# A change to a kernel

A Trainium2 kernel in Tile for eight cores. Each change is traced through the code before it is run; then its result is given, and at the end why.

## The inputs

From the reference program:

~~~python
kernel_name = 'mk_sandwich_d1_jaxref_r8_95e8ee'
~~~

The reference program's inputs, by name, type and shape, before any split over the cores:

~~~text
L0_attn_hidden_size: bfloat16 [4, 512, 512]
L0_attn_Wq_c: bfloat16 [192, 512]
L0_attn_bq_c: bfloat16 [192]
L0_attn_Wq_up: bfloat16 [6144, 192]
L0_attn_bq_up: bfloat16 [6144]
L0_attn_Wkv_c: bfloat16 [128, 512]
L0_attn_bkv_c: bfloat16 [128]
L0_attn_Wkv_up: bfloat16 [8192, 64]
L0_attn_bkv_up: bfloat16 [8192]
L0_attn_Wo: bfloat16 [512, 128]
L0_attn_bo: bfloat16 [512]
L0_ffn_w1: bfloat16 [1376, 512]
L0_ffn_w2: bfloat16 [1376, 512]
L0_ffn_w3: bfloat16 [512, 1376]
~~~

## The kernel

This version passes the check below.

~~~python
import contextlib
import numpy as np
import concourse.bass as bass
import concourse.tile as tile
from concourse import mybir
from concourse.masks import make_identity
F32 = mybir.dt.float32
BF16 = mybir.dt.bfloat16
I16 = mybir.dt.int16
I32 = mybir.dt.int32
ALU = mybir.AluOpType
ACT = mybir.ActivationFunctionType
AX = mybir.AxisListType
NF4 = np.array([-1.0, -0.6961928009986877, -0.5250730514526367, -0.39491748809814453, -0.28444138169288635,
                -0.18477343022823334, -0.09105003625154495, 0.0, 0.07958029955625534, 0.16093020141124725,
                0.24611230194568634, 0.33791524171829224, 0.44070982933044434, 0.5626170039176941,
                0.7229568362236023, 1.0], dtype=np.float32)
XS, CS = 32000.0, 16384.0
BOUNDS = ((NF4[:-1] + NF4[1:]) * np.float32(0.5)).astype(np.float32)
STEPS = np.diff(np.rint(NF4.astype(np.float64) * CS))
EPS = 1e-5
SCALE = float(1.0 / np.sqrt(192.0))
ALL8 = ("core_a", "core_b", "hbm")
GROUP = [list(range(8))]
def input_shard_spec():
    return {
        "L0_attn_hidden_size": (("core_a", "core_b"), None, None),
        "L0_attn_Wq_up": (ALL8, None),
        "L0_attn_bq_up": (ALL8,),
        "L0_attn_Wkv_up": (ALL8, None),
        "L0_ffn_w1": (ALL8, None),
        "L0_ffn_w2": (ALL8, None),
        "L0_ffn_w3": (ALL8, None),
    }
def kernel(tc, ins, outs):
    nc = tc.nc
    x_in = ins["L0_attn_hidden_size"]
    wqc, bqc = ins["L0_attn_Wq_c"], ins["L0_attn_bq_c"]
    wqu, bqu = ins["L0_attn_Wq_up"], ins["L0_attn_bq_up"]
    wkc, bkc = ins["L0_attn_Wkv_c"], ins["L0_attn_bkv_c"]
    wku, bku = ins["L0_attn_Wkv_up"], ins["L0_attn_bkv_up"]
    wo, bo = ins["L0_attn_Wo"], ins["L0_attn_bo"]
    w1, w2, w3 = ins["L0_ffn_w1"], ins["L0_ffn_w2"], ins["L0_ffn_w3"]
    out = outs[0]
    with contextlib.ExitStack() as es:
        cst = es.enter_context(tc.sbuf_pool(name="cst", bufs=1))
        wk = es.enter_context(tc.sbuf_pool(name="wk", bufs=2))
        ps_s = es.enter_context(tc.psum_pool(name="ps_s", bufs=2))
        ps_q = es.enter_context(tc.psum_pool(name="ps_q", bufs=1))
        ps_v = es.enter_context(tc.psum_pool(name="ps_v", bufs=1))
        ps_m = es.enter_context(tc.psum_pool(name="ps_m", bufs=1))
        ps_o = es.enter_context(tc.psum_pool(name="ps_o", bufs=1))
        dr = es.enter_context(tc.tile_pool(name="dr", bufs=1, space=bass.MemoryType.DRAM))
        x_sb = cst.tile([128, 4, 512], BF16, name="x_sb")
        xv = x_in[0].rearrange("(t p) d -> p t d", p=128)
        nc.sync.dma_start(out=x_sb[:, 0:2, :], in_=xv[:, 0:2, :])
        wkk = cst.tile([128, 4, 64], BF16, name="wkk")
        wku_h = wku[:, :].rearrange("(h kv r) c -> kv r h c", h=4, kv=2)
        nc.scalar.dma_start(out=wkk[:], in_=wku_h[0])
        wqn = cst.tile([128, 4, 256], BF16, name="wqn")
        wqr = cst.tile([64, 4, 256], BF16, name="wqr")
        nc.vector.memset(wqn[:, :, 192:256], 0.0)
        nc.vector.memset(wqr[:, :, 192:256], 0.0)
        wqu_h = wqu[:, :].rearrange("(h r) c -> r h c", h=4)
        bqu_h = bqu[:].rearrange("(h r o) -> r h o", h=4, o=1)
        nc.sync.dma_start(out=x_sb[:, 2:4, :], in_=xv[:, 2:4, :])
        nc.scalar.dma_start(out=wqn[:, :, 0:192], in_=wqu_h[0:128])
        nc.scalar.dma_start(out=wqr[:, :, 0:192], in_=wqu_h[128:192])
        with nc.allow_non_contiguous_dma(reason="small bias columns"):
            nc.sync.dma_start(out=wqn[:, :, 192:193], in_=bqu_h[0:128])
            nc.sync.dma_start(out=wqr[:, :, 192:193], in_=bqu_h[128:192])
        wkc_sb = cst.tile([128, 512], BF16, name="wkc_sb")
        nc.sync.dma_start(out=wkc_sb[:], in_=wkc[:, :])
        wqc_sb = cst.tile([96, 2, 512], BF16, name="wqc_sb")
        nc.sync.dma_start(out=wqc_sb[:], in_=wqc[:, :].rearrange("(t p) d -> p t d", p=96))
        wa = cst.tile([128, 3, 512], BF16, name="wa")
        nc.vector.memset(wa[:, 2, :], 0.0)
        nc.sync.dma_start(out=wa[:, 0, :], in_=w1[0:128, :])
        nc.sync.dma_start(out=wa[:, 1, :], in_=w2[0:128, :])
        nc.sync.dma_start(out=wa[0:44, 2, :], in_=w1[128:172, :])
        nc.sync.dma_start(out=wa[44:88, 2, :], in_=w2[128:172, :])
        wvv = cst.tile([128, 4, 64], BF16, name="wvv")
        nc.sync.dma_start(out=wvv[:], in_=wku_h[1])
        wb = cst.tile([128, 704], BF16, name="wb")
        nc.vector.memset(wb[:, 640:704], 0.0)
        w3f = w3[:, :].flatten()
        nc.sync.dma_start(out=wb[:, 0:640], in_=w3f[0:81920].rearrange("(p f) -> p f", p=128))
        nc.sync.dma_start(out=wb[0:96, 640:704], in_=w3f[81920:88064].rearrange("(p f) -> p f", p=96))
        bv_sb = cst.tile([32, 128], BF16, name="bv_sb")
        nc.sync.dma_start(out=bv_sb[:], in_=bku[:].rearrange("(h r) -> h r", h=32)[:, 128:256])
        bo_sb = cst.tile([1, 512], BF16, name="bo_sb")
        nc.sync.dma_start(out=bo_sb[:], in_=bo[:].rearrange("(o r) -> o r", o=1))
        wo_sb = cst.tile([128, 4, 128], BF16, name="wo_sb")
        nc.sync.dma_start(out=wo_sb[:], in_=wo[:, :].rearrange("(t p) v -> p t v", p=128))
        ident = cst.tile([128, 128], BF16, name="ident")
        make_identity(nc, ident[:])
        bcol = cst.tile([128, 3], BF16, name="bcol")
        with nc.allow_non_contiguous_dma(reason="small bias columns"):
            nc.gpsimd.dma_start(out=bcol[:, 0:1], in_=bkc[:].rearrange("(p o) -> p o", o=1))
            nc.gpsimd.dma_start(out=bcol[:, 1:2], in_=bqc[0:128].rearrange("(p o) -> p o", o=1))
            nc.gpsimd.dma_start(out=bcol[0:64, 2:3], in_=bqc[128:192].rearrange("(p o) -> p o", o=1))
        own_pe = (nc.tensor.partition_id() % 2) * 256
        own_dve = (nc.vector.partition_id() % 2) * 2
        warm = cst.tile([128, 512], BF16, name="warm")
        nc.vector.memset(warm[:], 0.0)
        eps_t = cst.tile([128, 1], F32, name="eps_t")
        nc.vector.memset(eps_t[:], EPS)
        ones = cst.tile([32, 128], BF16, name="ones")
        nc.vector.memset(ones[:], 1.0)
        kva = cst.tile([128, 4, 65], BF16, name="kva")
        nc.vector.memset(kva[:, :, 64:65], 1.0)
        qc = cst.tile([128, 2, 256], BF16, name="qc")
        nc.vector.memset(qc[64:128, 1, :], 0.0)
        nc.vector.memset(qc[64:65, 1, :], 1.0)
        xT = cst.tile([128, 4, 4, 128], BF16, name="xT")
        mm = cst.tile([128, 2, 512], BF16, name="mm")
        em = [cst.tile([128, 8, 512], BF16, name=f"em{i}") for i in range(2)]
        mv_ = cst.tile([128, 256], BF16, name="mv_")
        ev = cst.tile([128, 8, 256], BF16, name="ev")
        wkT = cst.tile([128, 4, 128], BF16, name="wkT")
        wqT = cst.tile([128, 4, 192], BF16, name="wqT")
        bcolf = cst.tile([128, 3], F32, name="bcolf")
        kvT = cst.tile([128, 512], BF16, name="kvT")
        scr = cst.tile([128, 1], F32, name="scr")
        def warm_up(n):
            pw = ps_o.tile([128, 512], F32, name="pw", tag="o")
            for i in range(n):
                nc.tensor.matmul(out=pw[:], lhsT=warm[:, 0:128], rhs=warm[:], start=(i == 0), stop=(i == n - 1))
        def transposes(srcs, pool=ps_m, tag="m"):
            pt = pool.tile([128, 1024], BF16, name="pt", tag=tag)
            off = 0
            for s in srcs:
                k, m = s.shape
                nc.tensor.transpose(pt[0:m, off:off + k], s, ident[0:k, 0:k])
                off += k
            return pt
        def means(srcs):
            n = len(srcs)
            mv = wk.tile([128, n, 2], F32, name="mv", tag=f"mv{n}")
            for i, src in enumerate(srcs):
                st = wk.tile([128, 6], F32, name="st", tag=f"st{i}")
                nc.vector.bn_stats(out=st[:], in_=src)
                nc.vector.bn_aggr(out=mv[:, i, :], in_=st[:])
            return mv
        def stats(src):
            mv = means([src])
            v = wk.tile([128, 1], F32, name="v")
            nc.vector.tensor_scalar(out=v[:], in0=mv[:, :, 1], scalar1=EPS, scalar2=None, op0=ALU.add)
            hv = wk.tile([128, 1], F32, name="hv")
            yi = wk.tile([128, 1], I32, name="yi")
            nc.vector.tensor_scalar(out=yi[:], in0=v[:].bitcast(I32), scalar1=-0.5, scalar2=float(0x5F3759DF), op0=ALU.mult, op1=ALU.add)
            nc.vector.tensor_scalar(out=hv[:], in0=v[:], scalar1=-0.5, scalar2=None, op0=ALU.mult)
            y = yi[:].bitcast(F32)
            rs = wk.tile([128, 1], F32, name="rs")
            sq = wk.tile([128, 1], F32, name="sq")
            for it in range(2):
                nc.vector.scalar_tensor_tensor(out=sq[:], in0=y, scalar=y, in1=hv[:], op0=ALU.mult, op1=ALU.mult)
                nc.vector.scalar_tensor_tensor(out=rs[:], in0=sq[:], scalar=1.5, in1=y, op0=ALU.add, op1=ALU.mult)
                y = rs[:]
            return mv, rs
        def stats_sqrt(srcs):
            n = len(srcs)
            mv = means(srcs)
            sd = wk.tile([128, n], F32, name="sd", tag=f"sd{n}")
            nc.scalar.activation(out=sd[:], in_=mv[:, :, 1], func=ACT.Sqrt, bias=eps_t[:])
            rs = wk.tile([128, n], F32, name="rs", tag=f"rs{n}s")
            nc.vector.reciprocal(out=rs[:], in_=sd[:])
            return mv, rs
        def normalize(dst, src, mv, rs, i):
            nc.vector.tensor_scalar(out=dst, in0=src, scalar1=mv[:, i, 0:1], scalar2=rs[:, i:i + 1],
                                    op0=ALU.subtract, op1=ALU.mult)
        END = 1e9
        m12 = cst.tile([128, 8, 172], BF16, name="m12")
        m3 = cst.tile([128, 704], BF16, name="m3")
        e12 = cst.tile([128, 8, 8, 172], BF16, name="e12")
        e3 = cst.tile([128, 8, 704], BF16, name="e3")
        am, xx = {}, {}
        wsrc = [wa[:].rearrange("p a (b k) -> p (a b) k", k=64), wb[:].rearrange("p (b k) -> p b k", k=64)]
        def nf4_scale(i):
            src = wsrc[i]
            nb = src.shape[1]
            am[i] = cst.tile([128, nb], F32, name=f"am{i}")
            for b0 in range(0, nb, 8):
                b1 = min(nb, b0 + 8)
                nc.vector.tensor_reduce(out=am[i][:, b0:b1], in_=src[:, b0:b1], axis=AX.X, op=ALU.max, apply_absolute_value=True)
            rc = cst.tile([128, nb], F32, name=f"rc{i}")
            nc.vector.tensor_scalar(out=rc[:], in0=am[i][:], scalar1=1.2e-38, scalar2=None, op0=ALU.max)
            nc.vector.reciprocal(out=rc[:], in_=rc[:])
            nc.vector.tensor_scalar(out=am[i][:], in0=am[i][:], scalar1=1.0 / CS, scalar2=None, op0=ALU.mult)
            xx[i] = cst.tile([128, nb, 64], F32, name=f"xx{i}")
            nc.gpsimd.tensor_tensor(out=xx[i][:], in0=src, in1=rc[:].unsqueeze(2).to_broadcast([128, nb, 64]), op=ALU.mult)
        def nf4(i, pool_levels, finish):
            nb = wsrc[i].shape[1]
            n = nb * 64
            xi = cst.tile([128, n], I16, name=f"xi{i}")
            nc.vector.tensor_scalar(out=xi[:], in0=xx[i][:].rearrange("p b k -> p (b k)"), scalar1=XS, scalar2=None, op0=ALU.mult)
            yield 60 + n // 2
            acs, late = {}, None
            for k in sorted(range(15), key=lambda k: k not in pool_levels[:2]):
                w = "p" if k in pool_levels else "d"
                first = w not in acs
                if first:
                    acs[w] = z = cst.tile([128, n], I16, name=f"ac{i}{w}")
                else:
                    z = wk.tile([128, n], I16, name="zz", tag=f"zz{i}{w}")
                up = k >= 7
                nc.vector.tensor_scalar(out=z[:], in0=xi[:], scalar1=float(BOUNDS[k]) * XS, scalar2=float(STEPS[k]) * (1 if up else -1),
                                        op0=ALU.is_gt if up else ALU.is_le, op1=ALU.mult)
                yield 70 + n // 4
                if late is not None:
                    nc.vector.tensor_tensor(out=acs["d"][:], in0=acs["d"][:], in1=late[:], op=ALU.add)
                    late = None
                    yield 70 + n // 2
                if not first:
                    if w == "p":
                        nc.gpsimd.tensor_tensor(out=acs[w][:], in0=acs[w][:], in1=z[:], op=ALU.add)
                    else:
                        late = z
            if late is not None:
                nc.vector.tensor_tensor(out=acs["d"][:], in0=acs["d"][:], in1=late[:], op=ALU.add)
                yield 70 + n // 2
            nc.vector.tensor_tensor(out=acs["d"][:], in0=acs["d"][:], in1=acs["p"][:], op=ALU.add)
            yield 70 + n // 2
            d = cst.tile([128, nb, 64], BF16, name=f"dq{i}")
            nc.vector.tensor_tensor(out=d[:], in0=acs["d"][:].rearrange("p (b k) -> p b k", k=64),
                                    in1=am[i][:].unsqueeze(2).to_broadcast([128, nb, 64]), op=ALU.mult)
            yield END
            yield from finish(d)
        PEE, ACTE, DVEE = mybir.EngineType.PE, mybir.EngineType.Activation, mybir.EngineType.DVE
        with tc.manual_schedule(engines={PEE, ACTE, DVEE}):
            warm_up(10)
            mv, rs = stats_sqrt([x_sb[:, t, :] for t in range(4)])
            for p in range(2):
                pm = (ps_v if p == 0 else ps_q).tile([128, 2, 2, 128], F32, name="pm", tag="v" if p == 0 else "q")
                for k in range(2):
                    for i in range(2):
                        nc.tensor.matmul(out=pm[:, k, i, 0:64], lhsT=wqn[:, 2 * p + i, 128 * k:128 * k + 128], rhs=wkk[:, 2 * p + i, :], start=True, stop=True)
                for k in range(2):
                    for i in range(2):
                        nc.tensor.matmul(out=pm[:, k, i, 64:128], lhsT=wqr[:, 2 * p + i, 128 * k:128 * k + 128], rhs=ident[0:64, 0:64], start=True, stop=True)
                nc.scalar.copy(out=mm[:, p, :], in_=pm[:].rearrange("p k i c -> p (k i c)"))
            ptk = transposes([wkc_sb[:, 128 * c:128 * c + 128] for c in range(4)])
            nc.scalar.copy(out=wkT[:].rearrange("p c k -> p (c k)"), in_=ptk[:, 0:512])
            xns = []
            for t in range(4):
                xn = wk.tile([128, 512], BF16, name="xn")
                normalize(xn[:], x_sb[:, t, :], mv, rs, t)
                pt = transposes([xn[:, 128 * c:128 * c + 128] for c in range(4)], ps_s, "s")
                src = pt[:, 0:512].rearrange("p (c k) -> p c k", c=4)
                if t == 0:
                    ptq = transposes([wqc_sb[:, u, 128 * c:128 * c + 128] for c in range(4) for u in range(2)])
                if t == 2:
                    nc.vector.tensor_copy(out=wqT[:].rearrange("p c k -> p (c k)"), in_=ptq[:, 0:768])
                nc.scalar.copy(out=xT[:, :, t, :], in_=src)
            nc.vector.tensor_copy(out=bcolf[:, 0:2], in_=bcol[:, 0:2])
            nc.vector.tensor_copy(out=bcolf[0:64, 2:3], in_=bcol[0:64, 2:3])
            nc.scalar.activation(out=scr[:], in_=eps_t[:], func=ACT.Exp)
            ptv = transposes([wvv[:, 2 * i:2 * i + 2, :].rearrange("p a k -> p (a k)") for i in range(2)])
            nc.vector.tensor_copy(out=mv_[:], in_=ptv[:, 0:256])
            pk = ps_v.tile([128, 512], F32, name="pk", tag="v")
            for t in range(3):
                for c in range(4):
                    nc.tensor.matmul(out=pk[:, 128 * t:128 * t + 128], lhsT=wkT[:, c, :], rhs=xT[:, c, t, :], start=(c == 0), stop=(c == 3))
            pq = ps_q.tile([128, 2, 256], F32, name="pq", tag="q")
            for m in range(2):
                n = 128 - 64 * m
                for c in range(4):
                    nc.tensor.matmul(out=pq[0:n, m, :], lhsT=wqT[:, c, 128 * m:128 * m + n],
                                     rhs=xT[:, c].rearrange("p t k -> p (t k)")[:, bass.ds(own_pe, 256)], start=(c == 0), stop=(c == 3))
                nc.vector.tensor_scalar(out=qc[0:n, m, :], in0=pq[0:n, m, :], scalar1=bcolf[0:n, 1 + m:2 + m], scalar2=None, op0=ALU.add)
            for c in range(4):
                nc.tensor.matmul(out=pk[:, 384:512], lhsT=wkT[:, c, :], rhs=xT[:, c, 3, :], start=(c == 0), stop=(c == 3))
            nf4_scale(0)
            nc.scalar.activation(out=kvT[:], in_=pk[:], func=ACT.Identity, bias=bcolf[:, 0:1])
        with tc.collective(replica_groups=GROUP, shared_outs=[em[0][:], ev[:], em[1][:]], sems=3) as cc:
            s0, s1, s2 = cc.sems
            waits = []
            for dst, src, sem in ((em[0], mm[:, 0, :], s0), (em[1], mm[:, 1, :], s1), (ev, mv_[:], s2)):
                waits.append((sem, cc.remote_dma_broadcast_einops(dst[:], src, remote_sem=sem, repeat="R p f -> S p R f"), dst))
            for sem, inc, dst in waits:
                cc.wait_inc(sem, inc, acquire=[dst[:]])
        def finish_w3(d):
            w3d = dr.tile([88064], BF16, name="w3d")
            db = d[:].rearrange("p b k -> p (b k)")
            nc.sync.dma_start(out=w3d[0:81920].rearrange("(p f) -> p f", p=128), in_=db[:, 0:640])
            nc.sync.dma_start(out=w3d[81920:88064].rearrange("(p f) -> p f", p=96), in_=db[0:96, 640:704])
            w3n = cst.tile([64, 1376], BF16, name="w3n")
            nc.sync.dma_start(out=w3n[:], in_=w3d[:].rearrange("(p f) -> p f", p=64))
            yield END
            yield END
            v3 = m3[:].rearrange("p (t d) -> p t d", t=11)
            nc.vector.memset(v3[:, 10, :], 0.0)
            pt = transposes([w3n[:, 128 * t:128 * t + 128] for t in range(10)])
            nc.vector.tensor_copy(out=m3[:, 0:640], in_=pt[:, 0:640])
            pt = transposes([w3n[:, 1280:1376]])
            nc.vector.tensor_copy(out=v3[0:96, 10, :], in_=pt[0:96, 0:64])
            yield END
        def finish_w12(d):
            da = d[:].rearrange("p (a b) k -> p a (b k)", a=3)
            v12 = m12[:].rearrange("p (w c) j -> p w c j", w=2)
            for w in range(2):
                pt = transposes([da[:, w, 128 * c:128 * c + 128] for c in range(4)])
                nc.vector.tensor_copy(out=v12[:, w, :, 0:128], in_=pt[:, 0:512].rearrange("p (c j) -> p c j", c=4))
                yield END
            pt = transposes([da[0:88, 2, 128 * c:128 * c + 128] for c in range(4)])
            nc.vector.tensor_copy(out=v12[:, :, :, 128:172].rearrange("p w c j -> p c w j"),
                                  in_=pt[:, 0:352].rearrange("p (c w j) -> p c w j", c=4, w=2))
            yield END
        def nf4_all():
            yield from nf4(0, (0, 2, 4, 6, 8, 10, 12), finish_w12)
            with tc.collective(replica_groups=GROUP, shared_outs=[e12[:]], sems=1) as cc:
                (r12,) = cc.sems
                i12 = cc.remote_dma_broadcast_einops(e12[:], m12[:], remote_sem=r12, repeat="R p g j -> S p g R j")
                cc.wait_inc(r12, i12, acquire=[e12[:]])
            yield from nf4(1, (0, 2, 4, 6, 8, 10, 12), finish_w3)
            with tc.collective(replica_groups=GROUP, shared_outs=[e3[:]], sems=1) as cc:
                (r3,) = cc.sems
                i3 = cc.remote_dma_broadcast_einops(e3[:], m3[:], remote_sem=r3, repeat="R p f -> S p R f")
                cc.wait_inc(r3, i3, acquire=[e3[:]])
        rl = cst.tile([128, 16, 4], F32, name="rl")
        poT = {}
        q, pTs, x, ct = {}, {}, {}, {}
        def att_q(it):
            a, j = divmod(it, 8)
            p, c = divmod(j, 4)
            pq = ps_q.tile([128, 4, 128], F32, name="pqh", tag="q")
            for i in range(4):
                for k in range(2):
                    w = em[p][:, 2 * c + i // 2, 256 * k + 128 * (i % 2):256 * k + 128 * (i % 2) + 128]
                    nc.tensor.matmul(out=pq[:, i, :], lhsT=w, rhs=qc[:, k, 128 * a:128 * a + 128], start=(k == 0), stop=(k == 1))
            q[it] = wk.tile([128, 512], BF16, name="qT")
            nc.scalar.copy(out=q[it][:], in_=pq[:].rearrange("p a k -> p (a k)"))
        def att_s(it, k2):
            if k2 == 0:
                pTs[it] = wk.tile([128, 4, 512], BF16, name="pT")
            s = ps_s.tile([128, 2, 512], F32, name="s", tag="s")
            for k in range(2):
                c = 2 * k2 + k
                nc.tensor.matmul(out=s[:, k, :], lhsT=kvT[:, 128 * c:128 * c + 128], rhs=q[it][:], start=True, stop=True)
            nc.scalar.activation(out=pTs[it][:, 2 * k2:2 * k2 + 2, :], in_=s[:], func=ACT.Exp, scale=SCALE)
        def att_v(it):
            pv = ps_v.tile([128, 4, 65], F32, name="pv", tag="v")
            for i in range(4):
                for c in range(4):
                    nc.tensor.matmul(out=pv[:, i, :], lhsT=pTs[it][:, c, 128 * i:128 * i + 128], rhs=kva[:, c, :],
                                     start=(c == 0), stop=(c == 3))
            nc.vector.reciprocal(out=rl[:, it, :], in_=pv[:, :, 64])
            x[it] = wk.tile([128, 4, 64], BF16, name="cx")
            nc.vector.tensor_tensor(out=x[it][:], in0=pv[:, :, 0:64], in1=rl[:, it, :].unsqueeze(2).to_broadcast([128, 4, 64]), op=ALU.mult)
        def att_t(it):
            pt = transposes([x[it][:, 2 * i:2 * i + 2, :].rearrange("p a k -> p (a k)") for i in range(2)])
            ct[it] = wk.tile([128, 2, 128], BF16, name="ct")
            nc.vector.tensor_copy(out=ct[it][:].rearrange("p a k -> p (a k)"), in_=pt[:, 0:256])
        def att_c(it):
            a, j = divmod(it, 8)
            p, c = divmod(j, 4)
            if j == 0:
                poT[a] = ps_o.tile([128, 128], F32, name="po", tag="o")
            for i in range(2):
                w = ev[:, 2 * c + i, 128 * p:128 * p + 128]
                nc.tensor.matmul(out=poT[a][:], lhsT=w, rhs=ct[it][:, i, :], start=(j == 0 and i == 0), stop=(j == 7 and i == 1))
        x1 = cst.tile([128, 2, 512], F32, name="x1")
        x2T = cst.tile([128, 2, 4, 128], BF16, name="x2T")
        woT = cst.tile([128, 512], BF16, name="woT")
        bvs = cst.tile([128, 1], F32, name="bvs")
        def small_weights():
            pt = transposes([wo_sb[:, t, :] for t in range(4)])
            nc.vector.tensor_copy(out=woT[:], in_=pt[:, 0:512])
            pb = ps_m.tile([128, 512], F32, name="pb", tag="m")
            nc.tensor.matmul(out=pb[:, 0:1], lhsT=bv_sb[:], rhs=ones[0:32, 0:1], start=True, stop=True)
            nc.vector.tensor_copy(out=bvs[:], in_=pb[:, 0:1])
        def att_out(a):
            oT = wk.tile([128, 128], BF16, name="oT")
            nc.vector.tensor_scalar(out=oT[:], in0=poT[a][:], scalar1=bvs[:], scalar2=None, op0=ALU.add)
            yield END
            pa = ps_m.tile([128, 512], F32, name="pa", tag="m")
            nc.tensor.matmul(out=pa[:], lhsT=oT[:], rhs=woT[:], start=True, stop=False)
            nc.tensor.matmul(out=pa[:], lhsT=ones[0:1, :], rhs=bo_sb[:], start=False, stop=True)
            pas = wk.tile([128, 512], F32, name="pas")
            nc.scalar.copy(out=pas[:], in_=pa[:])
            yield END
            mv, rs = stats(pas[:])
            z = wk.tile([128, 512], F32, name="z")
            nc.vector.scalar_tensor_tensor(out=z[:], in0=pas[:], scalar=rs[:], in1=x_sb[:, bass.ds(own_dve + a, 1), :].rearrange("p o d -> p (o d)"),
                                           op0=ALU.mult, op1=ALU.add)
            c1 = wk.tile([128, 1], F32, name="c1")
            nc.vector.tensor_tensor(out=c1[:], in0=mv[:, 0, 0:1], in1=rs[:], op=ALU.mult)
            yield END
            mv, rs = stats(z[:])
            xn = wk.tile([128, 512], BF16, name="xn")
            normalize(xn[:], z[:], mv, rs, 0)
            nc.gpsimd.tensor_scalar(out=x1[:, a, :], in0=z[:], scalar1=c1[:], scalar2=None, op0=ALU.subtract)
            yield END
            pt = transposes([xn[:, 128 * c:128 * c + 128] for c in range(4)])
            nc.scalar.copy(out=x2T[:, a].rearrange("p c k -> p (c k)"), in_=pt[:, 0:512])
            yield END
        v12 = e12[:].rearrange("p (w c) r j -> p w c (r j)", w=2)
        v3 = e3[:].rearrange("p r (t d) -> p r t d", t=11)
        def gate_up(a):
            hT[a] = cst.tile([128, 11, 128], BF16, name=f"hT{a}")
            for t2 in range(6):
                nt = 2 if t2 < 5 else 1
                rows = 128 if t2 < 5 else 96
                pg = ps_s.tile([128, 2, 2, 128], F32, name="pg", tag="s")
                for i in range(nt):
                    t = 2 * t2 + i
                    for u in range(2):
                        for c in range(4):
                            nc.tensor.matmul(out=pg[0:rows, u, i, :], lhsT=v12[:, u, c, 128 * t:128 * t + rows], rhs=x2T[:, a, c, :],
                                             start=(c == 0), stop=(c == 3))
                sg = wk.tile([128, 2, 128], F32, name="sg")
                sl = (slice(0, rows), slice(0, nt))
                gate, up = pg[0:rows, 0, 0:nt, :], pg[0:rows, 1, 0:nt, :]
                nc.scalar.activation(out=sg[sl], in_=gate, func=ACT.Tanh, scale=0.5)
                nc.vector.scalar_tensor_tensor(out=sg[sl], in0=sg[sl], scalar=1.0, in1=gate, op0=ALU.add, op1=ALU.mult)
                nc.vector.scalar_tensor_tensor(out=hT[a][0:rows, 2 * t2:2 * t2 + nt, :], in0=sg[sl], scalar=0.5, in1=up, op0=ALU.mult, op1=ALU.mult)
                yield
        def down(a):
            pd = ps_v.tile([128, 512], F32, name="pd", tag="v")
            for k in range(11):
                rows = 128 if k < 10 else 96
                nc.tensor.matmul(out=pd[:], lhsT=hT[a][0:rows, k, :], rhs=v3[0:rows, :, k, :], start=(k == 0), stop=(k == 10))
            return pd
        outv = out[:, :, :].rearrange("b s d -> (b s) d").rearrange("(r t p) d -> t p r d", r=8, t=2)
        def send(a, pd):
            mv, rs = stats_sqrt([pd[:]])
            y = wk.tile([128, 512], F32, name="y")
            res = [cst.tile([128, 8, 256], BF16, name=f"res{a}{i}") for i in range(2)]
            for i in range(2):
                cs = slice(256 * i, 256 * i + 256)
                normalize(y[:, cs], pd[:, cs], mv, rs, 0)
                nc.vector.tensor_tensor(out=fin[a][i][:], in0=y[:, cs], in1=x1[:, a, cs], op=ALU.add)
            with tc.collective(replica_groups=GROUP, shared_outs=[r[:] for r in res], sems=2) as cc:
                inc = [cc.remote_dma_broadcast_einops(res[i][:], fin[a][i][:], remote_sem=cc.sems[i], repeat="R p f -> S p R f") for i in range(2)]
                for i in range(2):
                    cc.wait_inc(cc.sems[i], inc[i], acquire=[res[i][:]])
            for i in range(2):
                (nc.sync if i == 0 else nc.scalar).dma_start(out=outv[a, :, :, 256 * i:256 * i + 256], in_=res[i][:])
        hT = {}
        fin = [[cst.tile([128, 256], BF16, name=f"fin{a}{i}") for i in range(2)] for a in range(2)]
        work = nf4_all()
        queue = []
        def advance(budget):
            if queue:
                if next(queue[0], None) is None:
                    queue.pop(0)
                budget -= 700
            while budget > 0:
                t = next(work, None)
                if t is None:
                    break
                budget -= t
        with tc.manual_schedule(engines={PEE, ACTE, DVEE}):
            att_q(0)
            att_s(0, 0)
            pt = ps_m.tile([128, 1024], BF16, name="pt", tag="m")
            for c in range(4):
                nc.tensor.transpose(pt[:, 64 * c:64 * c + 64], kvT[0:64, 128 * c:128 * c + 128], ident[0:64, 0:64])
            nc.vector.tensor_copy(out=kva[:, :, 0:64], in_=pt[:, 0:256].rearrange("p (c k) -> p c k", c=4))
            att_q(1)
            att_s(0, 1)
            nf4_scale(1)
            advance(3000)
            for it in range(17):
                if it < 15:
                    att_s(it + 1, 0)
                if it < 14:
                    att_q(it + 2)
                if it > 0:
                    att_t(it - 1)
                if it < 16:
                    att_v(it)
                if it < 15:
                    att_s(it + 1, 1)
                if it > 0:
                    att_c(it - 1)
                if it == 2:
                    small_weights()
                if it == 8:
                    queue.append(att_out(0))
                advance(1250 if it < 15 else 0)
        with tc.manual_schedule(engines={PEE}):
            ao, g0, g1 = att_out(1), gate_up(0), gate_up(1)
            next(ao)
            next(ao)
            for i in range(6):
                next(g0)
                if i == 1:
                    next(ao)
                if i == 3:
                    next(ao)
            next(ao)
            for _ in g0:
                pass
            for _ in g1:
                pass
            nc.scalar.activation(out=scr[:], in_=hT[1][:, 9, 0:1], func=ACT.Sqrt, scale=0.0, bias=eps_t[:])
            advance(1e12)
            pd0 = down(0)
            send(0, pd0)
            pd1 = down(1)
            send(1, pd1)
~~~

## The check

Each version is built for the chip and then run in the instruction-level simulator with its race detector on. The run must end, and the outputs must be finite and agree with the reference within bounds. A version can fail by a data race, a semaphore race, a deadlock, NaN or inf, wrong values, a read of memory that it has not written, or a refusal by the build. The simulator fills memory that was never written with NaN and refuses most reads of bytes that still belong to an earlier tile. Tile gives a tile its slot at its first write; tiles of one tag take their slots in the order in which the code first writes them, while other ready work may be reordered; a deadlock over slots is found when the kernel is built.

## Change 1, to the kernel above

~~~diff
--- before.py
+++ after.py
@@ -92,6 +92,9 @@
         nc.sync.dma_start(out=bo_sb[:], in_=bo[:].rearrange("(o r) -> o r", o=1))
         wo_sb = cst.tile([128, 4, 128], BF16, name="wo_sb")
         nc.sync.dma_start(out=wo_sb[:], in_=wo[:, :].rearrange("(t p) v -> p t v", p=128))
+        own = (nc.sync.partition_id() % 2) * 256
+        xo = cst.tile([128, 2, 512], BF16, name="xo")
+        nc.sync.dma_start(out=xo[:], in_=x_in[0, bass.ds(own, 256), :].rearrange("(t p) d -> p t d", p=128))
         ident = cst.tile([128, 128], BF16, name="ident")
         make_identity(nc, ident[:])
         bcol = cst.tile([128, 3], BF16, name="bcol")
@@ -99,8 +102,6 @@
             nc.gpsimd.dma_start(out=bcol[:, 0:1], in_=bkc[:].rearrange("(p o) -> p o", o=1))
             nc.gpsimd.dma_start(out=bcol[:, 1:2], in_=bqc[0:128].rearrange("(p o) -> p o", o=1))
             nc.gpsimd.dma_start(out=bcol[0:64, 2:3], in_=bqc[128:192].rearrange("(p o) -> p o", o=1))
-        own_pe = (nc.tensor.partition_id() % 2) * 256
-        own_dve = (nc.vector.partition_id() % 2) * 2
         warm = cst.tile([128, 512], BF16, name="warm")
         nc.vector.memset(warm[:], 0.0)
         eps_t = cst.tile([128, 1], F32, name="eps_t")
@@ -174,27 +175,30 @@
         m3 = cst.tile([128, 704], BF16, name="m3")
         e12 = cst.tile([128, 8, 8, 172], BF16, name="e12")
         e3 = cst.tile([128, 8, 704], BF16, name="e3")
-        am, xx = {}, {}
+        am, rc, xi = {}, {}, {}
         wsrc = [wa[:].rearrange("p a (b k) -> p (a b) k", k=64), wb[:].rearrange("p (b k) -> p b k", k=64)]
         def nf4_scale(i):
             src = wsrc[i]
             nb = src.shape[1]
+            parts = [(b0, min(nb, b0 + 8)) for b0 in range(0, nb, 8)]
             am[i] = cst.tile([128, nb], F32, name=f"am{i}")
-            for b0 in range(0, nb, 8):
-                b1 = min(nb, b0 + 8)
+            rc[i] = cst.tile([128, nb], F32, name=f"rc{i}")
+            xi[i] = cst.tile([128, nb, 64], I16, name=f"xi{i}")
+            for b0, b1 in parts:
                 nc.vector.tensor_reduce(out=am[i][:, b0:b1], in_=src[:, b0:b1], axis=AX.X, op=ALU.max, apply_absolute_value=True)
-            rc = cst.tile([128, nb], F32, name=f"rc{i}")
-            nc.vector.tensor_scalar(out=rc[:], in0=am[i][:], scalar1=1.2e-38, scalar2=None, op0=ALU.max)
-            nc.vector.reciprocal(out=rc[:], in_=rc[:])
+                yield
+            nc.vector.tensor_scalar(out=rc[i][:], in0=am[i][:], scalar1=4e-34, scalar2=1.0 / XS, op0=ALU.max, op1=ALU.mult)
+            nc.vector.reciprocal(out=rc[i][:], in_=rc[i][:])
             nc.vector.tensor_scalar(out=am[i][:], in0=am[i][:], scalar1=1.0 / CS, scalar2=None, op0=ALU.mult)
-            xx[i] = cst.tile([128, nb, 64], F32, name=f"xx{i}")
-            nc.gpsimd.tensor_tensor(out=xx[i][:], in0=src, in1=rc[:].unsqueeze(2).to_broadcast([128, nb, 64]), op=ALU.mult)
+            yield
+            for b0, b1 in parts:
+                nc.vector.tensor_tensor(out=xi[i][:, b0:b1], in0=src[:, b0:b1],
+                                        in1=rc[i][:, b0:b1].unsqueeze(2).to_broadcast([128, b1 - b0, 64]), op=ALU.mult)
+                yield
         def nf4(i, pool_levels, finish):
             nb = wsrc[i].shape[1]
             n = nb * 64
-            xi = cst.tile([128, n], I16, name=f"xi{i}")
-            nc.vector.tensor_scalar(out=xi[:], in0=xx[i][:].rearrange("p b k -> p (b k)"), scalar1=XS, scalar2=None, op0=ALU.mult)
-            yield 60 + n // 2
+            xf = xi[i][:].rearrange("p b k -> p (b k)")
             acs, late = {}, None
             for k in sorted(range(15), key=lambda k: k not in pool_levels[:2]):
                 w = "p" if k in pool_levels else "d"
@@ -204,7 +208,7 @@
                 else:
                     z = wk.tile([128, n], I16, name="zz", tag=f"zz{i}{w}")
                 up = k >= 7
-                nc.vector.tensor_scalar(out=z[:], in0=xi[:], scalar1=float(BOUNDS[k]) * XS, scalar2=float(STEPS[k]) * (1 if up else -1),
+                nc.vector.tensor_scalar(out=z[:], in0=xf, scalar1=float(BOUNDS[k]) * XS, scalar2=float(STEPS[k]) * (1 if up else -1),
                                         op0=ALU.is_gt if up else ALU.is_le, op1=ALU.mult)
                 yield 70 + n // 4
                 if late is not None:
@@ -222,13 +226,13 @@
             nc.vector.tensor_tensor(out=acs["d"][:], in0=acs["d"][:], in1=acs["p"][:], op=ALU.add)
             yield 70 + n // 2
             d = cst.tile([128, nb, 64], BF16, name=f"dq{i}")
-            nc.vector.tensor_tensor(out=d[:], in0=acs["d"][:].rearrange("p (b k) -> p b k", k=64),
-                                    in1=am[i][:].unsqueeze(2).to_broadcast([128, nb, 64]), op=ALU.mult)
-            yield END
-            yield from finish(d)
+            yield from finish(d, lambda b0, b1: nc.vector.tensor_tensor(
+                out=d[:, b0:b1], in0=acs["d"][:].rearrange("p (b k) -> p b k", k=64)[:, b0:b1],
+                in1=am[i][:, b0:b1].unsqueeze(2).to_broadcast([128, b1 - b0, 64]), op=ALU.mult))
         PEE, ACTE, DVEE = mybir.EngineType.PE, mybir.EngineType.Activation, mybir.EngineType.DVE
         with tc.manual_schedule(engines={PEE, ACTE, DVEE}):
-            warm_up(10)
+            own_pe = (nc.tensor.partition_id() % 2) * 256
+            warm_up(9)
             mv, rs = stats_sqrt([x_sb[:, t, :] for t in range(4)])
             for p in range(2):
                 pm = (ps_v if p == 0 else ps_q).tile([128, 2, 2, 128], F32, name="pm", tag="v" if p == 0 else "q")
@@ -241,37 +245,44 @@
                 nc.scalar.copy(out=mm[:, p, :], in_=pm[:].rearrange("p k i c -> p (k i c)"))
             ptk = transposes([wkc_sb[:, 128 * c:128 * c + 128] for c in range(4)])
             nc.scalar.copy(out=wkT[:].rearrange("p c k -> p (c k)"), in_=ptk[:, 0:512])
+            warm_up(2)
+            scale0 = nf4_scale(0)
             xns = []
             for t in range(4):
-                xn = wk.tile([128, 512], BF16, name="xn")
+                xn = cst.tile([128, 512], BF16, name=f"xn{t}")
                 normalize(xn[:], x_sb[:, t, :], mv, rs, t)
-                pt = transposes([xn[:, 128 * c:128 * c + 128] for c in range(4)], ps_s, "s")
+                xns.append(xn)
+            for t in range(4):
+                pool, tag = ((ps_s, "s"), (ps_s, "s"), (ps_v, "v"), (ps_q, "q"))[t]
+                pt = transposes([xns[t][:, 128 * c:128 * c + 128] for c in range(4)], pool, tag)
                 src = pt[:, 0:512].rearrange("p (c k) -> p c k", c=4)
-                if t == 0:
+                (nc.vector.tensor_copy if t == 3 else nc.scalar.copy)(out=xT[:, :, t, :], in_=src)
+                if t == 1:
                     ptq = transposes([wqc_sb[:, u, 128 * c:128 * c + 128] for c in range(4) for u in range(2)])
-                if t == 2:
                     nc.vector.tensor_copy(out=wqT[:].rearrange("p c k -> p (c k)"), in_=ptq[:, 0:768])
-                nc.scalar.copy(out=xT[:, :, t, :], in_=src)
+            nc.scalar.activation(out=scr[:], in_=eps_t[:], func=ACT.Exp)
             nc.vector.tensor_copy(out=bcolf[:, 0:2], in_=bcol[:, 0:2])
             nc.vector.tensor_copy(out=bcolf[0:64, 2:3], in_=bcol[0:64, 2:3])
-            nc.scalar.activation(out=scr[:], in_=eps_t[:], func=ACT.Exp)
-            ptv = transposes([wvv[:, 2 * i:2 * i + 2, :].rearrange("p a k -> p (a k)") for i in range(2)])
-            nc.vector.tensor_copy(out=mv_[:], in_=ptv[:, 0:256])
-            pk = ps_v.tile([128, 512], F32, name="pk", tag="v")
-            for t in range(3):
-                for c in range(4):
-                    nc.tensor.matmul(out=pk[:, 128 * t:128 * t + 128], lhsT=wkT[:, c, :], rhs=xT[:, c, t, :], start=(c == 0), stop=(c == 3))
+            for _ in range(4):
+                next(scale0)
+            warm_up(2)
             pq = ps_q.tile([128, 2, 256], F32, name="pq", tag="q")
             for m in range(2):
                 n = 128 - 64 * m
                 for c in range(4):
                     nc.tensor.matmul(out=pq[0:n, m, :], lhsT=wqT[:, c, 128 * m:128 * m + n],
                                      rhs=xT[:, c].rearrange("p t k -> p (t k)")[:, bass.ds(own_pe, 256)], start=(c == 0), stop=(c == 3))
+            for m in range(2):
+                n = 128 - 64 * m
                 nc.vector.tensor_scalar(out=qc[0:n, m, :], in0=pq[0:n, m, :], scalar1=bcolf[0:n, 1 + m:2 + m], scalar2=None, op0=ALU.add)
+            pk = ps_v.tile([128, 512], F32, name="pk", tag="v")
             for c in range(4):
-                nc.tensor.matmul(out=pk[:, 384:512], lhsT=wkT[:, c, :], rhs=xT[:, c, 3, :], start=(c == 0), stop=(c == 3))
-            nf4_scale(0)
+                nc.tensor.matmul(out=pk[:], lhsT=wkT[:, c, :], rhs=xT[:, c].rearrange("p t k -> p (t k)"), start=(c == 0), stop=(c == 3))
             nc.scalar.activation(out=kvT[:], in_=pk[:], func=ACT.Identity, bias=bcolf[:, 0:1])
+            ptv = transposes([wvv[:, 2 * i:2 * i + 2, :].rearrange("p a k -> p (a k)") for i in range(2)])
+            nc.vector.tensor_copy(out=mv_[:], in_=ptv[:, 0:256])
+            for _ in scale0:
+                pass
         with tc.collective(replica_groups=GROUP, shared_outs=[em[0][:], ev[:], em[1][:]], sems=3) as cc:
             s0, s1, s2 = cc.sems
             waits = []
@@ -279,7 +290,8 @@
                 waits.append((sem, cc.remote_dma_broadcast_einops(dst[:], src, remote_sem=sem, repeat="R p f -> S p R f"), dst))
             for sem, inc, dst in waits:
                 cc.wait_inc(sem, inc, acquire=[dst[:]])
-        def finish_w3(d):
+        def finish_w3(d, scale):
+            scale(0, 11)
             w3d = dr.tile([88064], BF16, name="w3d")
             db = d[:].rearrange("p b k -> p (b k)")
             nc.sync.dma_start(out=w3d[0:81920].rearrange("(p f) -> p f", p=128), in_=db[:, 0:640])
@@ -288,35 +300,36 @@
             nc.sync.dma_start(out=w3n[:], in_=w3d[:].rearrange("(p f) -> p f", p=64))
             yield END
             yield END
+            yield END
             v3 = m3[:].rearrange("p (t d) -> p t d", t=11)
             nc.vector.memset(v3[:, 10, :], 0.0)
             pt = transposes([w3n[:, 128 * t:128 * t + 128] for t in range(10)])
             nc.vector.tensor_copy(out=m3[:, 0:640], in_=pt[:, 0:640])
             pt = transposes([w3n[:, 1280:1376]])
             nc.vector.tensor_copy(out=v3[0:96, 10, :], in_=pt[0:96, 0:64])
-            yield END
-        def finish_w12(d):
+            with tc.collective(replica_groups=GROUP, shared_outs=[e3[:]], sems=1) as cc:
+                (r3,) = cc.sems
+                i3 = cc.remote_dma_broadcast_einops(e3[:], m3[:], remote_sem=r3, repeat="R p f -> S p R f")
+                cc.wait_inc(r3, i3, acquire=[e3[:]])
+            yield END
+        def finish_w12(d, scale):
             da = d[:].rearrange("p (a b) k -> p a (b k)", a=3)
             v12 = m12[:].rearrange("p (w c) j -> p w c j", w=2)
-            for w in range(2):
-                pt = transposes([da[:, w, 128 * c:128 * c + 128] for c in range(4)])
-                nc.vector.tensor_copy(out=v12[:, w, :, 0:128], in_=pt[:, 0:512].rearrange("p (c j) -> p c j", c=4))
+            for w in range(3):
+                scale(8 * w, 8 * w + 8)
                 yield END
-            pt = transposes([da[0:88, 2, 128 * c:128 * c + 128] for c in range(4)])
-            nc.vector.tensor_copy(out=v12[:, :, :, 128:172].rearrange("p w c j -> p c w j"),
-                                  in_=pt[:, 0:352].rearrange("p (c w j) -> p c w j", c=4, w=2))
-            yield END
-        def nf4_all():
-            yield from nf4(0, (0, 2, 4, 6, 8, 10, 12), finish_w12)
+                if w < 2:
+                    pt = transposes([da[:, w, 128 * c:128 * c + 128] for c in range(4)])
+                    nc.vector.tensor_copy(out=v12[:, w, :, 0:128], in_=pt[:, 0:512].rearrange("p (c j) -> p c j", c=4))
+                else:
+                    pt = transposes([da[0:88, 2, 128 * c:128 * c + 128] for c in range(4)])
+                    nc.vector.tensor_copy(out=v12[:, :, :, 128:172].rearrange("p w c j -> p c w j"),
+                                          in_=pt[:, 0:352].rearrange("p (c w j) -> p c w j", c=4, w=2))
             with tc.collective(replica_groups=GROUP, shared_outs=[e12[:]], sems=1) as cc:
                 (r12,) = cc.sems
                 i12 = cc.remote_dma_broadcast_einops(e12[:], m12[:], remote_sem=r12, repeat="R p g j -> S p g R j")
                 cc.wait_inc(r12, i12, acquire=[e12[:]])
-            yield from nf4(1, (0, 2, 4, 6, 8, 10, 12), finish_w3)
-            with tc.collective(replica_groups=GROUP, shared_outs=[e3[:]], sems=1) as cc:
-                (r3,) = cc.sems
-                i3 = cc.remote_dma_broadcast_einops(e3[:], m3[:], remote_sem=r3, repeat="R p f -> S p R f")
-                cc.wait_inc(r3, i3, acquire=[e3[:]])
+            yield END
         rl = cst.tile([128, 16, 4], F32, name="rl")
         poT = {}
         q, pTs, x, ct = {}, {}, {}, {}
@@ -373,19 +386,17 @@
             oT = wk.tile([128, 128], BF16, name="oT")
             nc.vector.tensor_scalar(out=oT[:], in0=poT[a][:], scalar1=bvs[:], scalar2=None, op0=ALU.add)
             yield END
-            pa = ps_m.tile([128, 512], F32, name="pa", tag="m")
+            pa = ps_q.tile([128, 512], F32, name="pa", tag="q")
             nc.tensor.matmul(out=pa[:], lhsT=oT[:], rhs=woT[:], start=True, stop=False)
             nc.tensor.matmul(out=pa[:], lhsT=ones[0:1, :], rhs=bo_sb[:], start=False, stop=True)
-            pas = wk.tile([128, 512], F32, name="pas")
-            nc.scalar.copy(out=pas[:], in_=pa[:])
-            yield END
-            mv, rs = stats(pas[:])
+            yield END
+            mv, rs = stats(pa[:])
             z = wk.tile([128, 512], F32, name="z")
-            nc.vector.scalar_tensor_tensor(out=z[:], in0=pas[:], scalar=rs[:], in1=x_sb[:, bass.ds(own_dve + a, 1), :].rearrange("p o d -> p (o d)"),
+            nc.vector.scalar_tensor_tensor(out=z[:], in0=pa[:], scalar=rs[:], in1=xo[:, a, :],
                                            op0=ALU.mult, op1=ALU.add)
+            yield END
             c1 = wk.tile([128, 1], F32, name="c1")
             nc.vector.tensor_tensor(out=c1[:], in0=mv[:, 0, 0:1], in1=rs[:], op=ALU.mult)
-            yield END
             mv, rs = stats(z[:])
             xn = wk.tile([128, 512], BF16, name="xn")
             normalize(xn[:], z[:], mv, rs, 0)
@@ -438,18 +449,21 @@
                 (nc.sync if i == 0 else nc.scalar).dma_start(out=outv[a, :, :, 256 * i:256 * i + 256], in_=res[i][:])
         hT = {}
         fin = [[cst.tile([128, 256], BF16, name=f"fin{a}{i}") for i in range(2)] for a in range(2)]
-        work = nf4_all()
-        queue = []
+        lanes = [[nf4(0, (0, 2, 4, 6, 8, 10, 12), finish_w12)], [nf4(1, (0, 2, 4, 6, 8, 9, 10, 12, 14), finish_w3)]]
+        carry = [0.0]
         def advance(budget):
-            if queue:
-                if next(queue[0], None) is None:
-                    queue.pop(0)
-                budget -= 700
-            while budget > 0:
-                t = next(work, None)
-                if t is None:
-                    break
-                budget -= t
+            budget += carry[0]
+            for lane in lanes:
+                while budget > 0 and lane:
+                    t = next(lane[0], None)
+                    if t is None:
+                        lane.pop()
+                    elif t == END:
+                        budget -= 500
+                        break
+                    else:
+                        budget -= t
+            carry[0] = min(0.0, budget)
         with tc.manual_schedule(engines={PEE, ACTE, DVEE}):
             att_q(0)
             att_s(0, 0)
@@ -459,43 +473,55 @@
             nc.vector.tensor_copy(out=kva[:, :, 0:64], in_=pt[:, 0:256].rearrange("p (c k) -> p c k", c=4))
             att_q(1)
             att_s(0, 1)
-            nf4_scale(1)
             advance(3000)
-            for it in range(17):
-                if it < 15:
-                    att_s(it + 1, 0)
+            for it in range(15):
+                att_s(it + 1, 0)
                 if it < 14:
                     att_q(it + 2)
                 if it > 0:
                     att_t(it - 1)
-                if it < 16:
-                    att_v(it)
-                if it < 15:
-                    att_s(it + 1, 1)
+                att_v(it)
+                att_s(it + 1, 1)
                 if it > 0:
                     att_c(it - 1)
+                if it == 1:
+                    for _ in nf4_scale(1):
+                        pass
                 if it == 2:
                     small_weights()
                 if it == 8:
-                    queue.append(att_out(0))
-                advance(1250 if it < 15 else 0)
+                    ao0 = att_out(0)
+                    next(ao0)
+                if it >= 13:
+                    next(ao0)
+                if it != 1:
+                    advance(1400)
+            g0, ao1 = gate_up(0), att_out(1)
+            att_t(14)
+            att_v(15)
+            next(ao0)
+            att_c(14)
+            next(ao0)
+            att_t(15)
+            next(g0)
+            att_c(15)
+            next(ao1)
+            next(g0)
+            next(ao1)
+            next(g0)
+            next(ao1)
         with tc.manual_schedule(engines={PEE}):
-            ao, g0, g1 = att_out(1), gate_up(0), gate_up(1)
-            next(ao)
-            next(ao)
-            for i in range(6):
-                next(g0)
-                if i == 1:
-                    next(ao)
-                if i == 3:
-                    next(ao)
-            next(ao)
+            next(ao1)
             for _ in g0:
                 pass
-            for _ in g1:
+            next(ao1)
+            for _ in gate_up(1):
                 pass
             nc.scalar.activation(out=scr[:], in_=hT[1][:, 9, 0:1], func=ACT.Sqrt, scale=0.0, bias=eps_t[:])
-            advance(1e12)
+            for lane in lanes:
+                for g in lane:
+                    for _ in g:
+                        pass
             pd0 = down(0)
             send(0, pd0)
             pd1 = down(1)
~~~

### Trace

1. The hunks, in diff order.
 - `xo` [128,2,512] BF16 is loaded on sync from `x_in[0, bass.ds(own, 256), :]`.
 - `own_dve` is removed, and `own_pe` moves into the first manual schedule.
 - `nf4_scale` becomes a generator. `xx` goes, and `xi[i]` (I16) is written by DVE directly, with `XS` folded into `rc[i]`.
 - `nf4` reads `xf`, and its last multiply becomes a `scale(b0, b1)` callback.
 - First schedule: `warm_up` is split, there are four `xn{t}` tiles, transposes go to tags s, s, v, q, and `pk` becomes N=512.
 - `finish_w3` and `finish_w12` take the callback and contain the collectives.
 - `att_out` puts `pa` in tag "q" and drops `pas`.
 - `advance` drives two lanes with a carry, lane 1 with nine pool levels.
 - The attention loop is cut to 15 trips, with its tail unrolled and mixed with `gate_up(0)`.

2. `xo`. Does it hold the rows that `x_sb[:, own_dve + a]` held? The sharded `x_in` gives 512 rows. `own` is 0 or 256, so the slice ends at 256 or 512, in bounds. `xo[p, a]` is row own + 128a + p. The old index selected tile 2·(id%2) + a, row p, which is the same row. Both are BF16, so HWDGE does no cast. The load writes all of `xo`.

3. `nf4_scale`. The clamp 4e-34 times 1/32000 is 1.25e-38, a normal fp32, with reciprocal 8e37, finite. A zero block gives 0·8e37 = 0. The block maximum gives about 32000, inside int16. The old path rounded x·rc and then multiplied by 32000; only a last-bit difference before integer rounding remains. Parts for nb=24 are (0,8),(8,16),(16,24); for nb=11, (0,8),(8,11). All of `xi` is written. `wa` and `wb` have their padding memset, so no unwritten byte enters.

4. Generator counts on `scale0`. Four `next` calls run three reductions and then the `rc`/`am` step. `for _ in scale0` runs the three multiplies before the schedule closes, so `xi[0]` and `am[0]` exist for lane 0.

5. First-schedule PSUM. Tag s takes 2 slots of 4 KiB (4 banks); q, v, m and o take one each, 8 in all. Could a slot wait behind its own release? `pm` p=0 (v) and p=1 (q) are freed by ACT copies written before the t=2 and t=3 transposes. The t=3 pt is freed by a DVE copy before `pq`; the t=2 pt by an ACT copy before `pk`. `ptk` is freed before `ptq`, and `ptq` at once at t=1 before `ptv`. Every release is written ahead of the next claim.

6. Accumulation in `pq` and `pk`. Group m=0 ends before m=1 starts. The Trainium skill's PSUM page says a first matmul clears the written-bits of the bank, not data, so m=0's sums survive and are read by DVE afterwards. `pk` is one 512-column group, one bank, with rhs `xT[:, c]` in (t k) order, the column order the four old pieces had. All four `xT[:, :, t, :]` are written first.

7. Can lane 1 touch `xi[1]` before `nf4_scale(1)` at it=1? Lane 0 has n=1536. Fifteen comparisons at 454 are 6810, seven late adds at 838 are 5866, and the final add is 838: 13514. Lane 1 gets budget only after lane 0 meets END. By it=0 only 3000+1400=4400 is given, so lane 1 has not begun.

8. Does `e12` get its data before `gate_up(0)`? Calls of 1400 come at it=0, 2, 3, and so on. After it=7 the total is 12800; work before the final add is 12676, so that add runs and the carry is -714. At it=8 the budget is 686: `scale(0,8)`, END, 186 left, lane 1 starts at 246, carry -60. At it=9 come w=0's transposes and `scale(8,16)`. At it=10, w=1's transposes and `scale(16,24)`. At it=11, w=2's transposes and the `e12` collective. The first `next(g0)` is after it=14, so the write and its wait are traced first.

9. Lane 1: n=704, 15·246=3690, five late adds at 422 are 2110, final 422, total 6222. Budget left over is 22600-13514-2000=7086, so `finish_w3` starts at it=14 and stops at its first END. The closing loop over `lanes` drains the rest, including the `e3` collective, before `down(0)`. Pool levels sum within ±16384, so the I16 partial sums hold. The level after a d comparison consumes `late`, the last included.

10. `att_out` segments and tag q. Segment 1 at it=8 reads `poT[0]` after `att_c(7)` in that trip, before `att_c(8)` claims o at it=9. `bvs` dates from it=2. Segment 2 at it=13 claims q for `pa` after `att_q(15)`, whose copy frees it. At it=14 `att_q` is not called, and segment 3 reads `pa` for `stats` and `z`, freeing it. Is a q claim trapped between? None is written there. `z` has one PSUM input, `pa`; `xo` is SBUF, which VectorE may take.

11. The tail. `att_t(14)` and `att_v(15)` precede segment 4; segment 5 writes `x2T[0]` before the first `next(g0)`. `att_t(15)` and `att_c(15)` precede `next(ao1)`, which reads `poT[1]`. `ao1` runs three segments there, a fourth and fifth later, and `gate_up(1)` begins after `x2T[1]`. Could PE waiting on `e12` ahead of `att_c(15)` close a cross-core cycle? The `e12` send depends only on work written by it=11, none on `att_c(15)`, so every core reaches its send.

12. Slots in `wk`. `mv` and `rs` of the first `stats` live until `c1` in segment 4, which is written before `stats(z)` claims the second of two slots. The next claim reuses the first after `c1`. No cycle.

13. Space. `xo` adds 2048 B and `xn0..3` add 4096 B; `xx` frees 6144+2816 B and `pas` frees 4096 B. The net falls.

14. Weighing. No fault was met. The riskiest new access is the `e12` read by `gate_up(0)` inside the schedule, closed by `i12 = cc.remote_dma_broadcast_einops(e12[:], ...)` with its `cc.wait_inc`, reached at it=11. Residual doubt lies in the sync register-addressed load. The forecast is a pass.

Verdict before the run: it passes the check (chance of passing: 86 in 100).

### Result

The version passed the check.

## Why change 1 passed

A near version deadlocked:

~~~text
concourse.bass_interp.DeadlockException: Deadlock detected!
Tile po_919 (needed by I-920, InstMatmult from kernel.py::369) is waiting for a slot of tag 'o' of pool 'ps_o' (bufs=1); all of that tag's slots are held by po_488.
If the tiles on a line above must be live at the same time, raise bufs= for their tag or give some of them another tag.
Core 0, ins I-921, InstMatmult from kernel.py::369 deadlocked waiting for instruction I-920, InstMatmult from kernel.py::369 to start in instruction I-921
Core 0, ins I-923, InstMatmult from kernel.py::136 deadlocked waiting for instruction I-921, InstMatmult from kernel.py::369 to start in instruction I-923
[cut]
~~~

From that version to this one (the hunks that bear on the fault; 7 others are left out):

~~~diff
--- before.py
+++ after.py
@@ -447,13 +450,8 @@
         hT = {}
         fin = [[cst.tile([128, 256], BF16, name=f"fin{a}{i}") for i in range(2)] for a in range(2)]
-        lanes = [[nf4(0, (0, 2, 4, 6, 8, 10, 12), finish_w12)], [nf4(1, (0, 2, 4, 6, 8, 10, 12), finish_w3)]]
-        queue = []
+        lanes = [[nf4(0, (0, 2, 4, 6, 8, 10, 12), finish_w12)], [nf4(1, (0, 2, 4, 6, 8, 9, 10, 12, 14), finish_w3)]]
         carry = [0.0]
         def advance(budget):
             budget += carry[0]
-            if queue:
-                if next(queue[0], None) is None:
-                    queue.pop(0)
-                budget -= 900
             for lane in lanes:
                 while budget > 0 and lane:
@@ -495,22 +490,31 @@
                 if it == 2:
                     small_weights()
-                if it == 10:
-                    queue.append(att_out(0))
-                if it < 15 and it != 1:
-                    advance(1450)
+                if it == 8:
+                    ao0 = att_out(0)
+                    next(ao0)
+                if it >= 13:
+                    next(ao0)
+                if it != 1:
+                    advance(1400)
+            g0, ao1 = gate_up(0), att_out(1)
+            att_t(14)
+            att_v(15)
+            next(ao0)
+            att_c(14)
+            next(ao0)
+            att_t(15)
+            next(g0)
+            att_c(15)
+            next(ao1)
+            next(g0)
+            next(ao1)
+            next(g0)
+            next(ao1)
         with tc.manual_schedule(engines={PEE}):
-            ao, g0, g1 = att_out(1), gate_up(0), gate_up(1)
-            next(ao)
-            next(ao)
-            for i in range(6):
-                next(g0)
-                if i == 1:
-                    next(ao)
-                if i == 3:
-                    next(ao)
-            next(ao)
+            next(ao1)
             for _ in g0:
                 pass
-            for _ in g1:
+            next(ao1)
+            for _ in gate_up(1):
                 pass
             nc.scalar.activation(out=scr[:], in_=hT[1][:, 9, 0:1], func=ACT.Sqrt, scale=0.0, bias=eps_t[:])
~~~

The easiest place to break is the one slot of tag 'o' (`ps_o`, bufs=1), which holds `poT[0]` and then `poT[1]`. `att_c(8)` has j=0 and claims the slot at it=9, so what matters is where the read of `poT[0]` that frees it is written. That read is the `oT` operation, the first segment of `att_out(0)`. In this version `if it == 8:` with `ao0 = att_out(0)` and `next(ao0)` writes it after `att_c(7)` in the same trip.

The near version had `if it == 10:` and `queue.append(att_out(0))`, so `oT` was written in the it=10 `advance`, after `att_c(8)`. The message names this: po_919, needed by matmul I-920, waits for tag 'o', held by po_488. PE is in a manual schedule, so its later instructions (I-921, I-923) stay behind I-920. DVE, kept in written order too, has `oT` behind `att_v(10)`'s reciprocal, which needs PE matmuls queued behind I-920, and the cycle closes.

The rule comes from the message and the code: with one slot, and PE and DVE kept in written order, the last read of the old tile on DVE must come before DVE work that needs PE matmuls queued behind the claim of the new one. The kernel before the change also queued `att_out(0)` at it=8 and called `advance(1250)` in that trip.

On a chip. No chip run of this version is shown, and a pass in the simulator leaves that open.

The trace in hindsight. The forecast was right. Step 10 decided it: "before `att_c(8)` claims o at it=9" is the order whose reversal deadlocked the near version. The recounts agree: 13514 and 6222 of work, 22600 of budget, and 7086 left for lane 1 after lane 0's 13514 and its four END charges of 500. Step 14 named the `e12` read as the riskiest access, while the near run shows the 'o' slot broke first. The pass settles, for the simulator, the register-addressed `xo` load and the slot orders of tags q, v and m.

To carry over. When a generator's segments are moved between trips of a manually scheduled loop, find for each single-slot PSUM tag the trip that claims the next tile, and check that the last read of the old tile is written before it.
